# A change to a kernel

A Trainium2 kernel in raw Bass. Each change is traced through the code before it is run; then its result is given, and at the end why.

## The inputs

The reference program's inputs, by name, type and shape:

~~~text
x: float32 [8, 256, 256]
ctx_768: float32 [8, 77, 192]
L0_xattn_Wq: float32 [256, 256]
L0_xattn_bq: float32 [256]
L0_xattn_Wk: float32 [192, 256]
L0_xattn_bk: float32 [256]
L0_xattn_Wv: float32 [192, 256]
L0_xattn_bv: float32 [256]
L0_xattn_Wo: float32 [256, 256]
L0_xattn_bo: float32 [256]
L0_ffn_router_w: float32 [256, 8]
L0_ffn_router_b: float32 [8]
L0_ffn_expert_w: float32 [8, 256, 256]
L0_ffn_expert_b: float32 [8, 256]
~~~

## The kernel

This version passes the check below. Parts that the changes do not touch are left out, as marked.

~~~python
from contextlib import ExitStack
import numpy as np
import concourse.bass as bass
from concourse import mybir
ALU = mybir.AluOpType
ACT = mybir.ActivationFunctionType
F32 = mybir.dt.float32
BF16 = mybir.dt.bfloat16
AX_X = mybir.AxisListType.X
P = 128
TWO_BF16_ONES = float(np.array([0x3F803F80], np.uint32).view(np.float32)[0])
def xattn_moe_kernel(nc, x, ctx_in, wq, bq, wk, bk, wv, bv, wo, bo, router_w, router_b, expert_w, expert_b, out):
    B, SQ, DM = x.shape
    _, SK, DC = ctx_in.shape
    NE = router_w.shape[1]
    HEADS = 16
    DH = DM // HEADS
    C = DM // P
    HC = P // DH
    T = SQ // P
    NT = B * T
    CC = 2
    DCC = DC // CC
    U = HEADS // 2
    HB = B // 2
    EPS = 1e-5
    QBLK, KBLK = (0, 0, 0, 1, 1, 2), (0, 1, 2, 0, 1, 0)
    NBLK = len(QBLK)
    QRING = 4
    SCALE = DH ** -0.5
    assert DM == 256 and SQ == 256 and T == 2 and C == 2 and B % 2 == 0
    x_v = x.rearrange("b (p i) d -> b p i d", i=T)
    out_v = out.rearrange("b (p i) d -> b p i d", i=T)
    q_dram = nc.dram_tensor("q_parts", (B, 3, DM, SQ), BF16, kind="Internal").ap()
    k_dram = nc.dram_tensor("k_parts", (3, DM, B * SK), BF16, kind="Internal").ap()
    with ExitStack() as ctx:
        def sb(name, shape, dt=F32):
            return ctx.enter_context(nc.sbuf_tensor(name, shape, dt))
        def sem(name):
            return ctx.enter_context(nc.semaphore(name))
        NBANK = 4
        bank = [ctx.enter_context(nc.psum_tensor(f"bank{i}", [P, 512], F32)) for i in range(NBANK)]
        s_ps = [ctx.enter_context(nc.psum_tensor(f"s_ps{i}", [P, 512], F32)) for i in range(2)]
        pv_ps = [ctx.enter_context(nc.psum_tensor(f"pv_ps{i}", [P, 512], F32)) for i in range(2)]
        ident = sb("ident", [P, P])
        identb = sb("identb", [P, P], BF16)
        iota_e = sb("iota_e", [P, NE])
        minus_half = sb("minus_half", [P, T])
        wq_sb = sb("wq_sb", [P, C, DM])
        wk_sb = sb("wk_sb", [DCC, CC, DM])
        wv_sb = sb("wv_sb", [DCC, CC, DM])
        wo_sb = sb("wo_sb", [P, C, DM])
        wr_sb = sb("wr_sb", [P, C, NE])
        we_sb = sb("we_sb", [P, C, NE, DM])
# ... lines 55 to 61 left out
        be_sb = sb("be_sb", [P, NE, DM])
        ctx_sb = sb("ctx_sb", [SK, B, DC])
        ctxT = sb("ctxT", [DCC, CC, B * SK])
        KROWS = NBLK * DH + 2
        kT = sb("kT", [P, C, B * SK])
        kr = sb("kr", [P, C, B * SK])
        kpart = sb("kpart", [P, 3, C, B * SK], BF16)
        kst = sb("kst", [KROWS, HEADS, B * SK], BF16)
        q32 = sb("q32", [P, C, SQ])
        qr = sb("qr", [P, C, SQ])
# ... lines 72 to 74 left out
        x_sb = sb("x_sb", [P, B, T, DM])
# ... lines 76 to 88 left out
        stats2 = sb("stats2", [P, B, T, 6])
        mv2 = sb("mv2", [P, B, T, 2])
        rstd2 = sb("rstd2", [P, B, T])
        xn2 = sb("xn2", [P, T, DM])
        xn2T = sb("xn2T", [P, C, B * SQ])
        lg = sb("lg", [P, NT, NE])
        lgm = sb("lgm", [P, NT, NE])
        elg = sb("elg", [P, NT, NE])
        lmx = sb("lmx", [P, NT])
        idx = sb("idx", [P, NT])
        cand = sb("cand", [P, NT, NE])
        gate = sb("gate", [P, NT])
        ohg = sb("ohg", [P, NT, NE])
        names = ("zeroed ident sel vaug_z vaug_set kst_ones probs_z wq wk wv bcol ctx wo bo router we be bqs bvb "
                 "ctxT ctxT_sb kT kT_sb kh kr km kl kwr krd xT xT_sb q q_sb qh qr qm ql nmrow "
                 "v v_sb bn1 ag1 var1 rstd1 xn1 bvo bo2 xbias mx smax nmh nml nm nm_sb "
                 "scores exp pv pv_sb oT rec onorm aT aT_sb wo_ps x2 bn2 ag2 var2 rstd2 xn2 x2T x2T_sb "
                 "lg_ps lg rt elg ffn acc out").split()
        S = {n: sem("s_" + n) for n in names}
        s_qwr = [sem(f"s_qwr{i}") for i in range(2)]
        s_qrd = [sem(f"s_qrd{i}") for i in range(QRING)]
        s_xload = [sem(f"s_xload{b}") for b in range(B)]
        FRONT, MAXI, BACK = 3, 1, -1
        STEPS = range(-FRONT, B + 2)
        def valid(b):
            return 0 <= b < B
        def jobs_at(step, u):
            m, f, k = step + MAXI, step + FRONT, step + BACK
            plan = {
                0: [("x2T", k - 1, 0), ("mx", m, 0), ("mx", m, 1), ("mx", m, 2)],
                1: [("mx", m, 3), ("mx", m, 4)],
                2: [("oT", k, 0), ("oT", k, 1), ("lg", k - 1, 0)],
                3: [("mx", m, 5), ("mx", m, 6), ("mx", m, 7)],
                4: [("aT", k, 0), ("v", f, 0)],
                5: [("nm", m, 0), ("wo", k, 0)],
                6: [("xT", f, 0)] + ([("bvo", step + 2, 0)] if step == -2 else []),
                7: [("q", f, 0)],
            }[u]
            return [j for j in plan if valid(j[1])]
        order = [j for step in STEPS for u in range(U) for j in jobs_at(step, u)]
        bank_of = {j: bank[n % NBANK] for n, j in enumerate(order)}
        before = {j: (order[n - NBANK] if n >= NBANK else None) for n, j in enumerate(order)}
        def freed_by(job):
            kind, b, k = job
            return {"mx": (S["smax"], 8 * b + k + 1), "nm": (S["nm_sb"], b + 1), "wo": (S["x2"], b + 1),
                    "x2T": (S["x2T_sb"], b + 1), "lg": (S["lg"], b + 1), "oT": (S["onorm"], T * b + k + 1),
                    "aT": (S["aT_sb"], b + 1), "xT": (S["xT_sb"], b + 1), "q": (S["q_sb"], C * (b + 1)),
                    "v": (S["v_sb"], b + 1), "bvo": (S["bo2"], 1)}[kind]
        block = ctx.enter_context(nc.Block())
        @block.sync
        def _(sp):
            sp.dma_start(x_sb[:, 0], x_v[0]).then_inc(s_xload[0], 16)
            sp.dma_start(wq_sb[:], wq.rearrange("(c p) n -> p c n", p=P)).then_inc(S["wq"], 16)
            for b in range(1, 4):
                sp.dma_start(x_sb[:, b], x_v[b]).then_inc(s_xload[b], 16)
            sp.dma_start(wo_sb[:], wo.rearrange("(c p) n -> p c n", p=P)).then_inc(S["wo"], 16)
            sp.dma_start(bo_sb[:], bo.unsqueeze(0).broadcast_to([P, DM])).then_inc(S["bo"], 16)
            sp.wait_ge(S["kl"], 1)
            sp.dma_start(k_dram.rearrange("t (c p) k -> p t c k", p=P), kpart[:]).then_inc(S["kwr"], 16)
            sp.wait_ge(S["kwr"], 16)
            for i, part in enumerate(KBLK):
                sp.dma_start(kst[i * DH:(i + 1) * DH],
                             k_dram[part].rearrange("(h d) k -> d h k", d=DH)).then_inc(S["krd"], 16)
            for b in range(4, B):
                sp.dma_start(x_sb[:, b], x_v[b]).then_inc(s_xload[b], 16)
            for step in STEPS:
                m, f = step + MAXI, step + FRONT
                if valid(m):
                    sp.wait_ge(S["nm_sb"], m + 1)
                    if m >= QRING:
                        sp.wait_ge(S["scores"], U * (m - QRING + 1))
                    for a in range(2):
                        sp.dma_start(qst[NBLK * DH + a:NBLK * DH + a + 1, m % QRING],
                                     nmaxT[a * HEADS:(a + 1) * HEADS, :]).then_inc(S["nmrow"], 16)
                if valid(f):
                    sp.wait_ge(S["ql"], f + 1)
                    sp.dma_start(q_dram[f].rearrange("t (c p) s -> p t c s", p=P), qpart[:, f % 2]).then_inc(s_qwr[f % 2], 16)
                    if f >= QRING:
                        sp.wait_ge(S["scores"], U * (f - QRING + 1))
                    sp.wait_ge(s_qwr[f % 2], 16 * (f // 2 + 1))
                    for i, part in enumerate(QBLK):
                        sp.dma_start(qst[i * DH:(i + 1) * DH, f % QRING],
                                     q_dram[f, part].rearrange("(h d) s -> d h s", d=DH)).then_inc(s_qrd[f % QRING], 16)
                if step == 0:
                    for c in range(C):
                        sp.dma_start(we_sb[:, c], expert_w[:, c * P:(c + 1) * P, :].rearrange("e p n -> p e n")).then_inc(S["we"], 16)
                    sp.dma_start(be_sb[:].rearrange("p e n -> p (e n)"),
                                 expert_b.rearrange("e n -> (e n)").unsqueeze(0).broadcast_to([P, NE * DM])).then_inc(S["be"], 16)
            for b in range(B):
                sp.wait_ge(S["acc"], 2 * NE * T * (b + 1))
                sp.dma_start(out_v[b], x_sb[:, b]).then_inc(S["out"], 16)
            sp.wait_ge(S["out"], 16 * B)
        @block.gpsimd
        def _(pool):
            g = nc.gpsimd
            g.memset(ident[:], 0.0).then_inc(S["zeroed"], 1)
            g.memset(identb[:], 0.0).then_inc(S["zeroed"], 1)
            g.memset(minus_half[:], -0.5).then_inc(S["zeroed"], 1)
            pool.wait_ge(S["zeroed"], 3)
            for m in (ident, identb):
                g.affine_select(out=m[:], in_=m[:], compare_op=ALU.not_equal, fill=1.0, base=0,
                                pattern=[[-1, P]], channel_multiplier=1).then_inc(S["ident"], 1)
            g.iota(iota_e[:], pattern=[[1, NE]], base=0, channel_multiplier=0,
                   allow_small_or_imprecise_dtypes=True).then_inc(S["ident"], 1)
            def norm1(b):
                pool.wait_ge(S["var1"], b + 1)
                g.tensor_tensor(rstd[:, b, :], mv[:, b, :, 1], minus_half[:], ALU.pow).then_inc(S["rstd1"], 1)
                pool.wait_ge(S["rstd1"], b + 1)
                if b >= 1:
                    pool.wait_ge(S["xT"], b)
                for i in range(T):
                    g.tensor_scalar(xn[:, i], x_sb[:, b, i], mv[:, b, i, 0:1], rstd[:, b, i:i + 1],
                                    ALU.add, ALU.mult).then_inc(S["xn1"], 1)
            norm1(0)
            g.memset(vaug[:], 0.0).then_inc(S["vaug_z"], 1)
            pool.wait_ge(S["vaug_z"], 1)
            g.memset(vaug[:, :, :, DH:DH + 1], 1.0).then_inc(S["vaug_set"], 1)
            for step in STEPS:
                k, f = step + BACK, step + FRONT
                if step >= 0 and valid(step):
                    pool.wait_ge(S["bo2"], 1)
                    pool.wait_ge(S["xn1"], T * (step + 1))
                    g.tensor_tensor(x_sb[:, step], x_sb[:, step], bo_sb[:].unsqueeze(1).broadcast_to([P, T, DM]),
                                    ALU.add).then_inc(S["xbias"], 1)
                if valid(k):
                    pool.wait_ge(S["var2"], k + 1)
                    g.tensor_tensor(rstd2[:, k, :], mv2[:, k, :, 1], minus_half[:], ALU.pow).then_inc(S["rstd2"], 1)
                    pool.wait_ge(S["rstd2"], k + 1)
                    if k >= 1:
                        pool.wait_ge(S["x2T"], k)
                    for i in range(T):
                        g.tensor_scalar(xn2[:, i], x_sb[:, k, i], mv2[:, k, i, 0:1], rstd2[:, k, i:i + 1],
                                        ALU.add, ALU.mult).then_inc(S["xn2"], 1)
                if valid(f):
                    pool.wait_ge(S["qm"], f + 1)
                    g.tensor_tensor(qpart[:, f % 2, 2], qr[:], qpart[:, f % 2, 1], ALU.subtract).then_inc(S["ql"], 1)
                if valid(f + 1):
                    norm1(f + 1)
        @block.scalar
        def _(act):
            a = nc.scalar
            act.dma_start(ctx_sb[:], ctx_in.rearrange("b s d -> s b d")).then_inc(S["ctx"], 16)
            act.dma_start(wk_sb[:], wk.rearrange("(c p) n -> p c n", p=DCC)).then_inc(S["wk"], 16)
            for bias, bias_sb in ((bk, bk_sb), (bq, bq_sb), (bv, bv_sb)):
                act.dma_start(bias_sb[:], bias.rearrange("(c p) -> p c", p=P),
                              allow_slow_non_contiguous=True).then_inc(S["bcol"], 16)
            act.dma_start(wv_sb[:], wv.rearrange("(c p) n -> p c n", p=DCC)).then_inc(S["wv"], 16)
            act.dma_start(wr_sb[:], router_w.rearrange("(c p) n -> p c n", p=P)).then_inc(S["router"], 16)
# ... lines 237 to 254 left out
            def take_xT(b):
                act.wait_ge(S["xT"], b + 1)
                if b >= 1:
                    act.wait_ge(S["q"], b)
                a.copy(xnT[:].rearrange("p c s -> p (c s)"), bank_of["xT", b, 0][:]).then_inc(S["xT_sb"], 1)
# ... lines 260 to 281 left out
            def take_pv(b, half):
                act.wait_ge(S["pv"], 4 * b + 2 * half + 2)
                if b >= 1:
                    act.wait_ge(S["oT"], T * b)
                a.copy(rawT[:, 2 * half:2 * half + 2, :].rearrange("p q s -> p (q s)"), pv_ps[half][:]).then_inc(S["pv_sb"], 1)
            def take_aT(b):
                act.wait_ge(S["aT"], b + 1)
                if b >= 1:
                    act.wait_ge(S["wo_ps"], b)
                a.copy(attnT[:].rearrange("p c s -> p (c s)"), bank_of["aT", b, 0][:]).then_inc(S["aT_sb"], 1)
            def take_x2T(b):
                act.wait_ge(S["x2T"], b + 1)
                a.copy(xn2T[:, :, b * SQ:(b + 1) * SQ],
                       bank_of["x2T", b, 0][:].rearrange("p (c s) -> p c s", c=C)).then_inc(S["x2T_sb"], 1)
            for step in STEPS:
                m, f, k = step + MAXI, step + FRONT, step + BACK
                for u in range(U):
                    if valid(step):
# ... lines 300 to 305 left out
                        a.activation(probs[0:SK, n % 4].rearrange("p r s -> p (r s)"), s_ps[n % 2][0:SK, :],
                                     ACT.Exp).then_inc(S["exp"], 1)
                    if u == 0 and valid(k):
                        take_pv(k, 1)
                    if u == 0 and valid(k - 1):
                        take_x2T(k - 1)
                    if u == 4:
                        if valid(step):
# ... lines 314 to 321 left out
                        take_xT(f)
                    if u == 7 and valid(f):
                        take_q(f)
            act.wait_ge(S["rt"], 2)
            a.activation(elg[:], lgm[:], ACT.Exp).then_inc(S["elg"], 1)
        @block.vector
        def _(dve):
            v = nc.vector
            def moments(b, stats_, mv_, n):
                for i in range(T):
                    v.bn_stats(stats_[:, b, i, :], x_sb[:, b, i, :]).then_inc(S["bn" + n], 1)
                for i in range(T):
                    dve.wait_ge(S["bn" + n], T * b + i + 1)
# ... lines 335 to 338 left out
            def first_moments(b):
                dve.wait_ge(s_xload[b], 16)
                moments(b, stats, mv, "1")
            def key_parts():
                dve.wait_ge(S["kh"], 1)
                v.tensor_tensor(kr[:], kT[:], kpart[:, 0], ALU.subtract).then_inc(S["kr"], 1)
                dve.wait_ge(S["kr"], 1)
                v.tensor_copy(kpart[:, 1], kr[:]).then_inc(S["km"], 1)
                dve.wait_ge(S["km"], 1)
                v.tensor_tensor(kpart[:, 2], kr[:], kpart[:, 1], ALU.subtract).then_inc(S["kl"], 1)
            def query_parts(b):
                dve.wait_ge(S["qh"], b + 1)
                if b >= 1:
                    dve.wait_ge(S["ql"], b)
                v.tensor_tensor(qr[:], q32[:], qpart[:, b % 2, 0], ALU.subtract).then_inc(S["qr"], 1)
                dve.wait_ge(S["qr"], b + 1)
                v.tensor_copy(qpart[:, b % 2, 1], qr[:]).then_inc(S["qm"], 1)
            def maxima(b, parts):
                for k in parts:
                    i, grp = k // 4, k % 4
                    dve.wait_ge(S["mx"], 8 * b + k + 1)
                    if b >= 1 and k == 0:
                        dve.wait_ge(S["nml"], b)
                    v.tensor_reduce(smax[:, i, 4 * grp:4 * grp + 4],
                                    bank_of["mx", b, k][:, 0:4 * SK].rearrange("p (h k) -> p h k", k=SK),
                                    AX_X, ALU.max).then_inc(S["smax"], 1)
# ... lines 365 to 385 left out
            def residual(b):
                dve.wait_ge(S["wo_ps"], b + 1)
                dve.wait_ge(S["xbias"], b + 1)
                v.tensor_tensor(x_sb[:, b], bank_of["wo", b, 0][:].rearrange("p (i d) -> p i d", i=T),
                                x_sb[:, b], ALU.add).then_inc(S["x2"], 1)
                dve.wait_ge(S["x2"], b + 1)
                moments(b, stats2, mv2, "2")
            def logits(b):
                dve.wait_ge(S["lg_ps"], b + 1)
                v.tensor_tensor(lg[:, T * b:T * b + T],
                                bank_of["lg", b, 0][:, 0:T * NE].rearrange("p (i e) -> p i e", i=T),
                                br_sb[:].unsqueeze(1).broadcast_to([P, T, NE]), ALU.add).then_inc(S["lg"], 1)
            first_moments(0)
            v.memset(probs[64:P], 0.0).then_inc(S["probs_z"], 1)
            v.memset(kst[NBLK * DH:KROWS].rearrange("p h k -> p (h k)").bitcast(F32), TWO_BF16_ONES).then_inc(S["kst_ones"], 1)
            for step in STEPS:
                m, f, k = step + MAXI, step + FRONT, step + BACK
                if valid(m):
                    maxima(m, range(0, 5))
                if valid(k):
                    divide(k)
                if valid(k - 1):
                    if k == 1:
                        dve.wait_ge(S["router"], 32)
                    logits(k - 1)
                if valid(m):
                    maxima(m, range(5, 8))
                    neg_max(m)
                if valid(k):
                    residual(k)
                if f == 0:
                    key_parts()
                if valid(f):
                    query_parts(f)
                if valid(f + 1):
                    first_moments(f + 1)
                if step == -2:
                    dve.wait_ge(S["bvo"], 1)
                    dve.wait_ge(S["bo"], 16)
                    v.tensor_tensor(bo_sb[:], bank_of["bvo", 0, 0][:, 0:DM], bo_sb[:], ALU.add).then_inc(S["bo2"], 1)
            dve.wait_ge(S["lg"], B)
            dve.wait_ge(S["ident"], 3)
            v.tensor_reduce(lmx[:], lg[:], AX_X, ALU.max).then_inc(S["rt"], 1)
            dve.wait_ge(S["rt"], 1)
            v.tensor_tensor(lgm[:], lg[:], lmx[:].unsqueeze(2).broadcast_to([P, NT, NE]), ALU.subtract).then_inc(S["rt"], 1)
            dve.wait_ge(S["rt"], 2)
            v.tensor_scalar(cand[:], lgm[:], 0.0, float(NE), ALU.is_lt, ALU.mult).then_inc(S["rt"], 1)
            dve.wait_ge(S["rt"], 3)
            v.tensor_tensor(cand[:], cand[:], iota_e[:].unsqueeze(1).broadcast_to([P, NT, NE]), ALU.add).then_inc(S["rt"], 1)
            dve.wait_ge(S["rt"], 4)
            v.tensor_reduce(idx[:], cand[:], AX_X, ALU.min).then_inc(S["rt"], 1)
            dve.wait_ge(S["rt"], 5)
            v.tensor_tensor(ohg[:], cand[:], idx[:].unsqueeze(2).broadcast_to([P, NT, NE]), ALU.is_equal).then_inc(S["rt"], 1)
            dve.wait_ge(S["elg"], 1)
            v.tensor_reduce(gate[:], elg[:], AX_X, ALU.add).then_inc(S["rt"], 1)
            dve.wait_ge(S["rt"], 7)
            v.reciprocal(gate[:], gate[:]).then_inc(S["rt"], 1)
            dve.wait_ge(S["rt"], 8)
            v.tensor_tensor(ohg[:], ohg[:], gate[:].unsqueeze(2).broadcast_to([P, NT, NE]), ALU.mult).then_inc(S["rt"], 1)
            dve.wait_ge(S["rt"], 9)
            dve.wait_ge(S["be"], 16)
            n = 0
            for t in range(NT):
                y = x_sb[:, t // T, t % T, :]
                for e in range(NE):
                    if n:
                        dve.wait_ge(S["acc"], n)
                    v.scalar_tensor_tensor(out=y, in0=be_sb[:, e, :], scalar=ohg[:, t, e:e + 1], in1=y,
                                           op0=ALU.mult, op1=ALU.add).then_inc(S["acc"], 1)
                    n += 1
                    g = (NE // 2) * t + e // 2
                    dve.wait_ge(S["ffn"], g + 1)
                    dve.wait_ge(S["acc"], n)
                    v.scalar_tensor_tensor(out=y, in0=bank[g % NBANK][:, (e % 2) * DM:(e % 2 + 1) * DM],
                                           scalar=ohg[:, t, e:e + 1], in1=y,
                                           op0=ALU.mult, op1=ALU.add).then_inc(S["acc"], 1)
                    n += 1
        @block.tensor
        def _(pe):
# ... lines 465 to 486 left out
            def job(j):
# ... lines 488 to 548 left out
                elif kind == "x2T":
                    pe.wait_ge(S["xn2"], T * (b + 1))
                    for c in range(C):
                        for i in range(T):
                            last = transpose(dst[:, c * SQ + i * P:c * SQ + (i + 1) * P],
                                             xn2[:, i, c * P:(c + 1) * P], ident[:])
                    last.then_inc(S["x2T"], 1)
                else:
                    pe.wait_ge(S["x2T_sb"], b + 1)
                    for i in range(T):
                        for c in range(C):
                            last = m_(dst[:, i * NE:(i + 1) * NE], xn2T[:, c, b * SQ + i * P:b * SQ + (i + 1) * P],
                                      wr_sb[:, c, :], start=(c == 0), stop=(c == C - 1))
                    last.then_inc(S["lg_ps"], 1)
            def scores(b, u):
                n = U * b + u
                if n >= 2:
                    pe.wait_ge(S["exp"], n - 1)
                if u == 0:
                    pe.wait_ge(S["nmrow"], 32 * (b + 1))
                for r in range(2):
                    last = m_(s_ps[n % 2][0:SK, r * SQ:(r + 1) * SQ], kst[:, 2 * u + r, b * SK:(b + 1) * SK],
                              qst[:, b % QRING, 2 * u + r, :], start=True, stop=True)
                last.then_inc(S["scores"], 1)
            def weighted(g):
                b, q = g // 4, g % 4
                pe.wait_ge(S["exp"], 2 * g + 2)
                if g >= 4:
                    pe.wait_ge(S["pv_sb"], g // 2 - 1)
                for j in range(4):
                    last = m_(pv_ps[q // 2][32 * j:32 * j + 32, (q % 2) * SQ:(q % 2 + 1) * SQ], vaug[:, b, 4 * q + j, :],
                              probs[:, (2 * g + j // 2) % 4, j % 2, :], start=True, stop=True)
                last.then_inc(S["pv"], 1)
            for step in STEPS:
                if step == -MAXI:
                    pe.wait_ge(S["krd"], 16 * NBLK)
                if step == 0:
                    pe.wait_ge(S["kst_ones"], 1)
                    pe.wait_ge(S["router"], 32)
                for u in range(U):
                    if valid(step):
# ... lines 590 to 592 left out
                        weighted(g)
                    for j in jobs_at(step, u):
                        job(j)
            pe.wait_ge(S["we"], 16 * C)
            for n in range(1, NBANK + 1):
                pe.wait_ge(*freed_by(order[-n]))
            for t in range(NT):
                for e2 in range(NE // 2):
                    g = (NE // 2) * t + e2
                    if g >= NBANK:
                        pe.wait_ge(S["acc"], 4 * (g - NBANK) + 4)
                    for c in range(C):
                        last = m_(bank[g % NBANK][:], xn2T[:, c, t * P:(t + 1) * P],
                                  we_sb[:, c, 2 * e2:2 * e2 + 2, :].rearrange("p e n -> p (e n)"),
                                  start=(c == 0), stop=(c == C - 1))
                    last.then_inc(S["ffn"], 1)
_INS = ['x', 'ctx_768', 'L0_xattn_Wq', 'L0_xattn_bq', 'L0_xattn_Wk', 'L0_xattn_bk', 'L0_xattn_Wv', 'L0_xattn_bv',
        'L0_xattn_Wo', 'L0_xattn_bo', 'L0_ffn_router_w', 'L0_ffn_router_b', 'L0_ffn_expert_w', 'L0_ffn_expert_b']
_OUTS = [((8, 256, 256), 'float32')]
def kernel(**inputs):
# ... lines 613 to 618 left out
    for name in _INS:
        a = _np.ascontiguousarray(inputs[name])
        arrays[f"in_{name}_dram"] = a
        args.append(nc.dram_tensor(f"in_{name}_dram", a.shape, _mybir.dt.from_np(a.dtype), kind="ExternalInput").ap())
    for i, (shape, dtype) in enumerate(_OUTS):
        dt = _mybir.dt.from_np(_np.dtype(dtype))
        args.append(nc.dram_tensor(f"out_{i}_dram", shape, dt, kind="ExternalOutput").ap())
# ... lines 626 to 630 left out
~~~

## The check

Each version is built for the chip and then run in the instruction-level simulator with its race detector on. The run must end, and the outputs must be finite and agree with the reference within bounds. A version can fail by a data race, a semaphore race, a deadlock, NaN or inf, wrong values, a read of memory that it has not written, or a refusal by the build. The simulator fills memory that was never written with NaN and refuses most reads of bytes that still belong to an earlier tile.

## Change 1, to the kernel above

~~~diff
--- before.py
+++ after.py
@@ -6,6 +6,8 @@
 ACT = mybir.ActivationFunctionType
 F32 = mybir.dt.float32
 BF16 = mybir.dt.bfloat16
+I32 = mybir.dt.int32
+U32 = mybir.dt.uint32
 AX_X = mybir.AxisListType.X
 P = 128
 TWO_BF16_ONES = float(np.array([0x3F803F80], np.uint32).view(np.float32)[0])
@@ -28,10 +30,16 @@
     NBLK = len(QBLK)
     QRING = 4
     SCALE = DH ** -0.5
+    RB = B - 2
+    RT = RB * T
+    ST = RT + NE - 1
+    XRING, YRING = 6, 4
     assert DM == 256 and SQ == 256 and T == 2 and C == 2 and B % 2 == 0
     x_v = x.rearrange("b (p i) d -> b p i d", i=T)
     out_v = out.rearrange("b (p i) d -> b p i d", i=T)
     q_dram = nc.dram_tensor("q_parts", (B, 3, DM, SQ), BF16, kind="Internal").ap()
+    sorted_x = nc.dram_tensor("sorted_x", (ST * P, DM), F32, kind="Internal").ap()
+    sorted_y = nc.dram_tensor("sorted_y", (ST * P, DM), F32, kind="Internal").ap()
     k_dram = nc.dram_tensor("k_parts", (3, DM, B * SK), BF16, kind="Internal").ap()
     with ExitStack() as ctx:
         def sb(name, shape, dt=F32):
@@ -46,6 +54,11 @@
         identb = sb("identb", [P, P], BF16)
         iota_e = sb("iota_e", [P, NE])
         minus_half = sb("minus_half", [P, T])
+        before_me = sb("before_me", [P, P], BF16)
+        all_ones = sb("all_ones", [P, P], BF16)
+        upto = sb("upto", [P, NE, NE])
+        iota_t = sb("iota_t", [P, ST])
+        iota_rows = sb("iota_rows", [P, RT])
         wq_sb = sb("wq_sb", [P, C, DM])
         wk_sb = sb("wk_sb", [DCC, CC, DM])
         wv_sb = sb("wv_sb", [DCC, CC, DM])
@@ -89,8 +102,8 @@
         stats2 = sb("stats2", [P, B, T, 6])
         mv2 = sb("mv2", [P, B, T, 2])
         rstd2 = sb("rstd2", [P, B, T])
-        xn2 = sb("xn2", [P, T, DM])
-        xn2T = sb("xn2T", [P, C, B * SQ])
+        xn2 = sb("xn2", [P, B, T, DM])
+        xn2T = sb("xn2T", [P, C, 2, SQ])
         lg = sb("lg", [P, NT, NE])
         lgm = sb("lgm", [P, NT, NE])
         elg = sb("elg", [P, NT, NE])
@@ -99,14 +112,34 @@
         cand = sb("cand", [P, NT, NE])
         gate = sb("gate", [P, NT])
         ohg = sb("ohg", [P, NT, NE])
+        oh = sb("oh", [P, RT + 1, NE], BF16)
+        over = sb("over", [P, NE, RT])
+        tiles_of = sb("tiles_of", [P, NE])
+        prefix = sb("prefix", [P, NE, NE])
+        end_tile = sb("end_tile", [P, NE])
+        start_tile = sb("start_tile", [P, NE])
+        row_e = sb("row_e", [P, RT, NE])
+        row_f = sb("row_f", [P, RT])
+        row = sb("row", [P, RT], I32)
+        past = sb("past", [1, ST, NE])
+        exp_f = sb("exp_f", [1, ST])
+        exp_of = sb("exp_of", [1, ST], I32)
+        zeros = kr[:, 0, 0:DM]
+        xs = [kpart[:].rearrange("p t c k -> p (t c k)").bitcast(F32)[:, n * DM:(n + 1) * DM] for n in range(XRING)]
+        ys = [kT[:].rearrange("p c k -> p (c k)")[:, n * DM:(n + 1) * DM] for n in range(YRING)]
+        xsT = [qr[:, n] for n in range(2)]
         names = ("zeroed ident sel vaug_z vaug_set kst_ones probs_z wq wk wv bcol ctx wo bo router we be bqs bvb "
                  "ctxT ctxT_sb kT kT_sb kh kr km kl kwr krd xT xT_sb q q_sb qh qr qm ql nmrow "
                  "v v_sb bn1 ag1 var1 rstd1 xn1 bvo bo2 xbias mx smax nmh nml nm nm_sb "
                  "scores exp pv pv_sb oT rec onorm aT aT_sb wo_ps x2 bn2 ag2 var2 rstd2 xn2 x2T x2T_sb "
-                 "lg_ps lg rt elg ffn acc out").split()
+                 "lg_ps lg rt elg ffn acc out "
+                 "sort_c oh_z zeros zfill rank sortd st exp_of scattered xsT xsT_sb y y_sb gated comb").split()
         S = {n: sem("s_" + n) for n in names}
         s_qwr = [sem(f"s_qwr{i}") for i in range(2)]
         s_qrd = [sem(f"s_qrd{i}") for i in range(QRING)]
+        s_xs = [sem(f"s_xs{i}") for i in range(XRING)]
+        s_ys = [sem(f"s_ys{i}") for i in range(YRING)]
+        s_back = [sem(f"s_back{b}") for b in range(RB)]
         s_xload = [sem(f"s_xload{b}") for b in range(B)]
         FRONT, MAXI, BACK = 3, 1, -1
         STEPS = range(-FRONT, B + 2)
@@ -115,16 +148,23 @@
         def jobs_at(step, u):
             m, f, k = step + MAXI, step + FRONT, step + BACK
             plan = {
-                0: [("x2T", k - 1, 0), ("mx", m, 0), ("mx", m, 1), ("mx", m, 2)],
+                0: [("x2T", k - 1, 0)] * (step < B) + [("mx", m, 0), ("mx", m, 1), ("mx", m, 2)],
                 1: [("mx", m, 3), ("mx", m, 4)],
-                2: [("oT", k, 0), ("oT", k, 1), ("lg", k - 1, 0)],
+                2: [("oT", k, 0), ("oT", k, 1)] + [("lg", k - 1, 0)] * (step < B),
                 3: [("mx", m, 5), ("mx", m, 6), ("mx", m, 7)],
-                4: [("aT", k, 0), ("v", f, 0)],
+                4: [("aT", k, 0), ("v", f, 0)] + [("rank", 0, 0)] * (step == RB + 1),
                 5: [("nm", m, 0), ("wo", k, 0)],
                 6: [("xT", f, 0)] + ([("bvo", step + 2, 0)] if step == -2 else []),
                 7: [("q", f, 0)],
             }[u]
+            plan = plan + {(B, 7): [("x2T", B - 2, 0)], (B + 1, 0): [("lg", B - 2, 0)], (B + 1, 1): [("x2T", B - 1, 0)],
+                     (B + 1, 3): [("lg", B - 1, 0)]}.get((step, u), [])
             return [j for j in plan if valid(j[1])]
+        def sorted_at(step, u):
+            if step < B:
+                return range(0)
+            first = {B: (0, 0, 0, 0, 1, 2, 4, 6, 9), B + 1: (9, 11, 13, 15, 17, ST, ST, ST, ST)}[step]
+            return range(first[u], first[u + 1])
         order = [j for step in STEPS for u in range(U) for j in jobs_at(step, u)]
         bank_of = {j: bank[n % NBANK] for n, j in enumerate(order)}
         before = {j: (order[n - NBANK] if n >= NBANK else None) for n, j in enumerate(order)}
@@ -133,7 +173,8 @@
             return {"mx": (S["smax"], 8 * b + k + 1), "nm": (S["nm_sb"], b + 1), "wo": (S["x2"], b + 1),
                     "x2T": (S["x2T_sb"], b + 1), "lg": (S["lg"], b + 1), "oT": (S["onorm"], T * b + k + 1),
                     "aT": (S["aT_sb"], b + 1), "xT": (S["xT_sb"], b + 1), "q": (S["q_sb"], C * (b + 1)),
-                    "v": (S["v_sb"], b + 1), "bvo": (S["bo2"], 1)}[kind]
+                    "v": (S["v_sb"], b + 1), "rank": (S["sortd"], 5),
+                    "bvo": (S["bo2"], 1)}[kind]
         block = ctx.enter_context(nc.Block())
         @block.sync
         def _(sp):
@@ -174,8 +215,25 @@
                         sp.dma_start(we_sb[:, c], expert_w[:, c * P:(c + 1) * P, :].rearrange("e p n -> p e n")).then_inc(S["we"], 16)
                     sp.dma_start(be_sb[:].rearrange("p e n -> p (e n)"),
                                  expert_b.rearrange("e n -> (e n)").unsqueeze(0).broadcast_to([P, NE * DM])).then_inc(S["be"], 16)
+                if step == 2:
+                    sp.wait_ge(S["zeros"], 1)
+                    sp.dma_start(sorted_x.rearrange("(t p) d -> p t d", p=P),
+                                 zeros.unsqueeze(1).broadcast_to([P, ST, DM])).then_inc(S["zfill"], 16)
+            sp.wait_ge(S["scattered"], 16 * RT)
+            for n in range(ST + XRING - 1):
+                if n < ST:
+                    if n >= XRING:
+                        sp.wait_ge(S["xsT"], n - XRING + 1)
+                    sp.dma_start(xs[n % XRING], sorted_x[n * P:(n + 1) * P, :]).then_inc(s_xs[n % XRING], 16)
+                m = n - XRING + 1
+                if m >= 0:
+                    sp.wait_ge(S["y_sb"], m + 1)
+                    sp.dma_start(sorted_y[m * P:(m + 1) * P, :], ys[m % YRING]).then_inc(s_ys[m % YRING], 16)
             for b in range(B):
-                sp.wait_ge(S["acc"], 2 * NE * T * (b + 1))
+                if b < RB:
+                    sp.wait_ge(S["comb"], b + 1)
+                else:
+                    sp.wait_ge(S["acc"], 2 * NE * T * (b - RB + 1))
                 sp.dma_start(out_v[b], x_sb[:, b]).then_inc(S["out"], 16)
             sp.wait_ge(S["out"], 16 * B)
         @block.gpsimd
@@ -190,6 +248,19 @@
                                 pattern=[[-1, P]], channel_multiplier=1).then_inc(S["ident"], 1)
             g.iota(iota_e[:], pattern=[[1, NE]], base=0, channel_multiplier=0,
                    allow_small_or_imprecise_dtypes=True).then_inc(S["ident"], 1)
+            g.memset(before_me[:], 1.0).then_inc(S["sort_c"], 1)
+            g.memset(all_ones[:], 1.0).then_inc(S["sort_c"], 1)
+            g.memset(upto[:], 1.0).then_inc(S["sort_c"], 1)
+            g.memset(oh[:], 0.0).then_inc(S["oh_z"], 1)
+            g.iota(iota_t[:], pattern=[[1, ST]], base=0, channel_multiplier=0,
+                   allow_small_or_imprecise_dtypes=True).then_inc(S["sort_c"], 1)
+            g.iota(iota_rows[:], pattern=[[P, RT]], base=0, channel_multiplier=0,
+                   allow_small_or_imprecise_dtypes=True).then_inc(S["sort_c"], 1)
+            pool.wait_ge(S["sort_c"], 5)
+            g.affine_select(out=before_me[:], in_=before_me[:], compare_op=ALU.is_gt, fill=0.0, base=0,
+                            pattern=[[1, P]], channel_multiplier=-1).then_inc(S["sort_c"], 1)
+            g.affine_select(out=upto[:], in_=upto[:], compare_op=ALU.is_ge, fill=0.0, base=0,
+                            pattern=[[1, NE], [-1, NE]], channel_multiplier=0).then_inc(S["sort_c"], 1)
             def norm1(b):
                 pool.wait_ge(S["var1"], b + 1)
                 g.tensor_tensor(rstd[:, b, :], mv[:, b, :, 1], minus_half[:], ALU.pow).then_inc(S["rstd1"], 1)
@@ -210,20 +281,34 @@
                     pool.wait_ge(S["xn1"], T * (step + 1))
                     g.tensor_tensor(x_sb[:, step], x_sb[:, step], bo_sb[:].unsqueeze(1).broadcast_to([P, T, DM]),
                                     ALU.add).then_inc(S["xbias"], 1)
+                if step == RB + 1:
+                    pool.wait_ge(S["sortd"], 7)
+                    pool.wait_ge(S["zfill"], 16)
+                    pool.wait_ge(S["xn2"], RT)
+                    for t in range(RT):
+                        g.indirect_dma_start(sorted_x[:, :], bass.IndirectOffsetOnAxis(ap=row[:, t:t + 1].bitcast(U32), axis=0),
+                                             xn2[:, t // T, t % T], None).then_inc(S["scattered"], 16)
                 if valid(k):
                     pool.wait_ge(S["var2"], k + 1)
                     g.tensor_tensor(rstd2[:, k, :], mv2[:, k, :, 1], minus_half[:], ALU.pow).then_inc(S["rstd2"], 1)
                     pool.wait_ge(S["rstd2"], k + 1)
-                    if k >= 1:
-                        pool.wait_ge(S["x2T"], k)
                     for i in range(T):
-                        g.tensor_scalar(xn2[:, i], x_sb[:, k, i], mv2[:, k, i, 0:1], rstd2[:, k, i:i + 1],
+                        g.tensor_scalar(xn2[:, k, i], x_sb[:, k, i], mv2[:, k, i, 0:1], rstd2[:, k, i:i + 1],
                                         ALU.add, ALU.mult).then_inc(S["xn2"], 1)
                 if valid(f):
                     pool.wait_ge(S["qm"], f + 1)
                     g.tensor_tensor(qpart[:, f % 2, 2], qr[:], qpart[:, f % 2, 1], ALU.subtract).then_inc(S["ql"], 1)
                 if valid(f + 1):
                     norm1(f + 1)
+            for n in range(YRING):
+                pool.wait_ge(s_ys[n], 16 * len(range(n, ST, YRING)))
+            pool.wait_ge(S["scattered"], 16 * RT)
+            for t in range(RT):
+                g.indirect_dma_start(xn2[:, t // T, t % T], None, sorted_y[:, :],
+                                     bass.IndirectOffsetOnAxis(ap=row[:, t:t + 1].bitcast(U32), axis=0)).then_inc(s_back[t // T], 16)
+            for b in range(RB):
+                pool.wait_ge(S["gated"], T * (b + 1))
+                g.tensor_tensor(x_sb[:, b], x_sb[:, b], xn2[:, b], ALU.add).then_inc(S["comb"], 1)
         @block.scalar
         def _(act):
             a = nc.scalar
@@ -291,8 +376,18 @@
                 a.copy(attnT[:].rearrange("p c s -> p (c s)"), bank_of["aT", b, 0][:]).then_inc(S["aT_sb"], 1)
             def take_x2T(b):
                 act.wait_ge(S["x2T"], b + 1)
-                a.copy(xn2T[:, :, b * SQ:(b + 1) * SQ],
+                if b >= 2:
+                    act.wait_ge(S["lg_ps"], b - 1)
+                a.copy(xn2T[:, :, b % 2, :],
                        bank_of["x2T", b, 0][:].rearrange("p (c s) -> p c s", c=C)).then_inc(S["x2T_sb"], 1)
+            def take_xsT(n):
+                act.wait_ge(S["xsT"], n + 1)
+                if n >= 2:
+                    act.wait_ge(S["y"], n - 1)
+                a.copy(xsT[n % 2], s_ps[n % 2][:, 0:DM]).then_inc(S["xsT_sb"], 1)
+            def exp_logits(t0, t1):
+                act.wait_ge(S["rt"], 2 if t0 == 0 else 11)
+                a.activation(elg[:, t0:t1], lgm[:, t0:t1], ACT.Exp).then_inc(S["elg"], 1)
             for step in STEPS:
                 m, f, k = step + MAXI, step + FRONT, step + BACK
                 for u in range(U):
@@ -307,7 +402,7 @@
                                      ACT.Exp).then_inc(S["exp"], 1)
                     if u == 0 and valid(k):
                         take_pv(k, 1)
-                    if u == 0 and valid(k - 1):
+                    if u == 0 and valid(k - 1) and step < B:
                         take_x2T(k - 1)
                     if u == 4:
                         if valid(step):
@@ -322,8 +417,22 @@
                         take_xT(f)
                     if u == 7 and valid(f):
                         take_q(f)
-            act.wait_ge(S["rt"], 2)
-            a.activation(elg[:], lgm[:], ACT.Exp).then_inc(S["elg"], 1)
+                    if step == RB + 1 and u == 6:
+                        exp_logits(0, RT)
+                    if (step, u) == (B, 7):
+                        take_x2T(B - 2)
+                    if (step, u) == (B + 1, 1):
+                        take_x2T(B - 1)
+                    for n in sorted_at(step, u):
+                        if n == 0:
+                            take_xsT(0)
+                        if n + 1 < ST:
+                            take_xsT(n + 1)
+            exp_logits(RT, NT)
+            act.wait_ge(S["rt"], 9)
+            for t in range(RT):
+                act.wait_ge(s_back[t // T], 16 * T)
+                a.mul(xn2[:, t // T, t % T], xn2[:, t // T, t % T], gate[:, t:t + 1]).then_inc(S["gated"], 1)
         @block.vector
         def _(dve):
             v = nc.vector
@@ -395,6 +504,69 @@
                 v.tensor_tensor(lg[:, T * b:T * b + T],
                                 bank_of["lg", b, 0][:, 0:T * NE].rearrange("p (i e) -> p i e", i=T),
                                 br_sb[:].unsqueeze(1).broadcast_to([P, T, NE]), ALU.add).then_inc(S["lg"], 1)
+            def route(t0, t1, r):
+                n = t1 - t0
+                dve.wait_ge(S["lg"], t1 // T)
+                dve.wait_ge(S["ident"], 3)
+                v.tensor_reduce(lmx[:, t0:t1], lg[:, t0:t1], AX_X, ALU.max).then_inc(S["rt"], 1)
+                dve.wait_ge(S["rt"], r + 1)
+                v.tensor_tensor(lgm[:, t0:t1], lg[:, t0:t1], lmx[:, t0:t1].unsqueeze(2).broadcast_to([P, n, NE]),
+                                ALU.subtract).then_inc(S["rt"], 1)
+                dve.wait_ge(S["rt"], r + 2)
+                v.tensor_scalar(cand[:, t0:t1], lgm[:, t0:t1], 0.0, float(NE), ALU.is_lt, ALU.mult).then_inc(S["rt"], 1)
+                dve.wait_ge(S["rt"], r + 3)
+                v.tensor_tensor(cand[:, t0:t1], cand[:, t0:t1], iota_e[:].unsqueeze(1).broadcast_to([P, n, NE]),
+                                ALU.add).then_inc(S["rt"], 1)
+                dve.wait_ge(S["rt"], r + 4)
+                v.tensor_reduce(idx[:, t0:t1], cand[:, t0:t1], AX_X, ALU.min).then_inc(S["rt"], 1)
+                dve.wait_ge(S["rt"], r + 5)
+                v.tensor_tensor(ohg[:, t0:t1], cand[:, t0:t1], idx[:, t0:t1].unsqueeze(2).broadcast_to([P, n, NE]),
+                                ALU.is_equal).then_inc(S["rt"], 1)
+                dve.wait_ge(S["rt"], r + 6)
+            def gates(t0, t1, r):
+                dve.wait_ge(S["elg"], 1 if t0 == 0 else 2)
+                v.tensor_reduce(gate[:, t0:t1], elg[:, t0:t1], AX_X, ALU.add).then_inc(S["rt"], 1)
+                dve.wait_ge(S["rt"], r + 7 + (t0 == 0))
+                v.reciprocal(gate[:, t0:t1], gate[:, t0:t1]).then_inc(S["rt"], 1)
+            def sort():
+                dve.wait_ge(S["oh_z"], 1)
+                dve.wait_ge(S["sort_c"], 7)
+                v.tensor_copy(oh[:, 0:RT], ohg[:, 0:RT]).then_inc(S["rt"], 1)
+                dve.wait_ge(S["rank"], 1)
+                rank = bank_of["rank", 0, 0][:, 0:(RT + 1) * NE].rearrange("p (t e) -> p t e", e=NE)
+                v.tensor_tensor(over[:], rank[:, RT].unsqueeze(2).broadcast_to([P, NE, RT]),
+                                iota_rows[:].unsqueeze(1).broadcast_to([P, NE, RT]), ALU.is_gt).then_inc(S["sortd"], 1)
+                dve.wait_ge(S["sortd"], 1)
+                v.tensor_reduce(tiles_of[:], over[:], AX_X, ALU.add).then_inc(S["sortd"], 1)
+                dve.wait_ge(S["sortd"], 2)
+                v.tensor_tensor(prefix[:], tiles_of[:].unsqueeze(1).broadcast_to([P, NE, NE]), upto[:],
+                                ALU.mult).then_inc(S["sortd"], 1)
+                dve.wait_ge(S["sortd"], 3)
+                v.tensor_reduce(end_tile[:], prefix[:], AX_X, ALU.add).then_inc(S["sortd"], 1)
+                dve.wait_ge(S["sortd"], 4)
+                v.tensor_tensor(start_tile[:], end_tile[:], tiles_of[:], ALU.subtract).then_inc(S["st"], 1)
+                dve.wait_ge(S["st"], 1)
+                v.scalar_tensor_tensor(out=row_e[:], in0=start_tile[:].unsqueeze(1).broadcast_to([P, RT, NE]),
+                                       scalar=float(P), in1=rank[:, 0:RT], op0=ALU.mult, op1=ALU.add).then_inc(S["sortd"], 1)
+                dve.wait_ge(S["sortd"], 5)
+                v.tensor_tensor(row_e[:], row_e[:], ohg[:, 0:RT], ALU.mult).then_inc(S["st"], 1)
+                dve.wait_ge(S["st"], 2)
+                v.tensor_reduce(row_f[:], row_e[:], AX_X, ALU.add).then_inc(S["sortd"], 1)
+                dve.wait_ge(S["sortd"], 6)
+                v.tensor_copy(row[:], row_f[:]).then_inc(S["sortd"], 1)
+                v.tensor_tensor(past[:], iota_t[0:1].unsqueeze(2).broadcast_to([1, ST, NE]),
+                                end_tile[0:1].unsqueeze(1).broadcast_to([1, ST, NE]), ALU.is_ge).then_inc(S["st"], 1)
+                dve.wait_ge(S["st"], 3)
+                v.tensor_reduce(exp_f[:], past[:], AX_X, ALU.add).then_inc(S["st"], 1)
+                dve.wait_ge(S["st"], 4)
+                v.tensor_scalar(exp_of[:], exp_f[:], float(NE - 1), None, ALU.min).then_inc(S["exp_of"], 1)
+            def take_y(n):
+                e = v.value_load(exp_of[0:1, n:n + 1], min_val=0, max_val=NE - 1)
+                if n >= YRING:
+                    dve.wait_ge(s_ys[n % YRING], 16 * (n // YRING))
+                dve.wait_ge(S["y"], n + 1)
+                v.tensor_tensor(ys[n % YRING].unsqueeze(1), pv_ps[n % 2][:, 0:DM].unsqueeze(1),
+                                be_sb[:, bass.ds(e, 1), :], ALU.add).then_inc(S["y_sb"], 1)
             first_moments(0)
             v.memset(probs[64:P], 0.0).then_inc(S["probs_z"], 1)
             v.memset(kst[NBLK * DH:KROWS].rearrange("p h k -> p (h k)").bitcast(F32), TWO_BF16_ONES).then_inc(S["kst_ones"], 1)
@@ -404,17 +576,42 @@
                     maxima(m, range(0, 5))
                 if valid(k):
                     divide(k)
-                if valid(k - 1):
+                if valid(k - 1) and step < B:
                     if k == 1:
                         dve.wait_ge(S["router"], 32)
                     logits(k - 1)
                 if valid(m):
                     maxima(m, range(5, 8))
                     neg_max(m)
+                if step == RB + 1:
+                    route(0, RT, 0)
+                    sort()
+                if step == B:
+                    dve.wait_ge(S["be"], 16)
+                    dve.wait_ge(S["exp_of"], 1)
+                    for u in range(6):
+                        for n in sorted_at(step, u):
+                            take_y(n)
                 if valid(k):
                     residual(k)
+                if step == RB + 1:
+                    gates(0, RT, 0)
+                if step == B:
+                    for u in range(6, U):
+                        for n in sorted_at(step, u):
+                            take_y(n)
+                if step == B + 1:
+                    for u in range(U):
+                        if u == 0:
+                            logits(B - 2)
+                        if u == 3:
+                            logits(B - 1)
+                        for n in sorted_at(step, u):
+                            take_y(n)
                 if f == 0:
                     key_parts()
+                    dve.wait_ge(S["kl"], 1)
+                    v.memset(zeros, 0.0).then_inc(S["zeros"], 1)
                 if valid(f):
                     query_parts(f)
                 if valid(f + 1):
@@ -423,29 +620,14 @@
                     dve.wait_ge(S["bvo"], 1)
                     dve.wait_ge(S["bo"], 16)
                     v.tensor_tensor(bo_sb[:], bank_of["bvo", 0, 0][:, 0:DM], bo_sb[:], ALU.add).then_inc(S["bo2"], 1)
-            dve.wait_ge(S["lg"], B)
-            dve.wait_ge(S["ident"], 3)
-            v.tensor_reduce(lmx[:], lg[:], AX_X, ALU.max).then_inc(S["rt"], 1)
-            dve.wait_ge(S["rt"], 1)
-            v.tensor_tensor(lgm[:], lg[:], lmx[:].unsqueeze(2).broadcast_to([P, NT, NE]), ALU.subtract).then_inc(S["rt"], 1)
-            dve.wait_ge(S["rt"], 2)
-            v.tensor_scalar(cand[:], lgm[:], 0.0, float(NE), ALU.is_lt, ALU.mult).then_inc(S["rt"], 1)
-            dve.wait_ge(S["rt"], 3)
-            v.tensor_tensor(cand[:], cand[:], iota_e[:].unsqueeze(1).broadcast_to([P, NT, NE]), ALU.add).then_inc(S["rt"], 1)
-            dve.wait_ge(S["rt"], 4)
-            v.tensor_reduce(idx[:], cand[:], AX_X, ALU.min).then_inc(S["rt"], 1)
-            dve.wait_ge(S["rt"], 5)
-            v.tensor_tensor(ohg[:], cand[:], idx[:].unsqueeze(2).broadcast_to([P, NT, NE]), ALU.is_equal).then_inc(S["rt"], 1)
-            dve.wait_ge(S["elg"], 1)
-            v.tensor_reduce(gate[:], elg[:], AX_X, ALU.add).then_inc(S["rt"], 1)
-            dve.wait_ge(S["rt"], 7)
-            v.reciprocal(gate[:], gate[:]).then_inc(S["rt"], 1)
-            dve.wait_ge(S["rt"], 8)
-            v.tensor_tensor(ohg[:], ohg[:], gate[:].unsqueeze(2).broadcast_to([P, NT, NE]), ALU.mult).then_inc(S["rt"], 1)
-            dve.wait_ge(S["rt"], 9)
-            dve.wait_ge(S["be"], 16)
+            route(RT, NT, 9)
+            gates(RT, NT, 9)
+            dve.wait_ge(S["rt"], 17)
+            v.tensor_tensor(ohg[:, RT:NT], ohg[:, RT:NT], gate[:, RT:NT].unsqueeze(2).broadcast_to([P, NT - RT, NE]),
+                            ALU.mult).then_inc(S["rt"], 1)
+            dve.wait_ge(S["rt"], 18)
             n = 0
-            for t in range(NT):
+            for t in range(RT, NT):
                 y = x_sb[:, t // T, t % T, :]
                 for e in range(NE):
                     if n:
@@ -453,7 +635,7 @@
                     v.scalar_tensor_tensor(out=y, in0=be_sb[:, e, :], scalar=ohg[:, t, e:e + 1], in1=y,
                                            op0=ALU.mult, op1=ALU.add).then_inc(S["acc"], 1)
                     n += 1
-                    g = (NE // 2) * t + e // 2
+                    g = (NE // 2) * (t - RT) + e // 2
                     dve.wait_ge(S["ffn"], g + 1)
                     dve.wait_ge(S["acc"], n)
                     v.scalar_tensor_tensor(out=y, in0=bank[g % NBANK][:, (e % 2) * DM:(e % 2 + 1) * DM],
@@ -551,13 +733,20 @@
                     for c in range(C):
                         for i in range(T):
                             last = transpose(dst[:, c * SQ + i * P:c * SQ + (i + 1) * P],
-                                             xn2[:, i, c * P:(c + 1) * P], ident[:])
+                                             xn2[:, b, i, c * P:(c + 1) * P], ident[:])
                     last.then_inc(S["x2T"], 1)
+                elif kind == "rank":
+                    pe.wait_ge(S["rt"], 7)
+                    m_(dst[:, 0:(RT + 1) * NE], before_me[:], oh[:].rearrange("p t e -> p (t e)"), start=True, stop=False)
+                    for t in range(RT):
+                        last = m_(dst[:, (t + 1) * NE:(RT + 1) * NE], all_ones[:],
+                                  oh[:, t].unsqueeze(1).broadcast_to([P, RT - t, NE]), start=False, stop=(t == RT - 1))
+                    last.then_inc(S["rank"], 1)
                 else:
                     pe.wait_ge(S["x2T_sb"], b + 1)
                     for i in range(T):
                         for c in range(C):
-                            last = m_(dst[:, i * NE:(i + 1) * NE], xn2T[:, c, b * SQ + i * P:b * SQ + (i + 1) * P],
+                            last = m_(dst[:, i * NE:(i + 1) * NE], xn2T[:, c, b % 2, i * P:(i + 1) * P],
                                       wr_sb[:, c, :], start=(c == 0), stop=(c == C - 1))
                     last.then_inc(S["lg_ps"], 1)
             def scores(b, u):
@@ -579,6 +768,23 @@
                     last = m_(pv_ps[q // 2][32 * j:32 * j + 32, (q % 2) * SQ:(q % 2 + 1) * SQ], vaug[:, b, 4 * q + j, :],
                               probs[:, (2 * g + j // 2) % 4, j % 2, :], start=True, stop=True)
                 last.then_inc(S["pv"], 1)
+            def turn(n):
+                pe.wait_ge(s_xs[n % XRING], 16 * (n // XRING + 1))
+                if n >= 2:
+                    pe.wait_ge(S["xsT_sb"], n - 1)
+                for c in range(C):
+                    last = transpose(s_ps[n % 2][:, c * P:(c + 1) * P],
+                                     xs[n % XRING][:, c * P:(c + 1) * P], ident[:])
+                last.then_inc(S["xsT"], 1)
+            def expert(n):
+                e = nc.tensor.value_load(exp_of[0:1, n:n + 1], min_val=0, max_val=NE - 1)
+                pe.wait_ge(S["xsT_sb"], n + 1)
+                if n >= 2:
+                    pe.wait_ge(S["y_sb"], n - 1)
+                for c in range(C):
+                    last = m_(pv_ps[n % 2][:, 0:DM], xsT[n % 2][:, c * P:(c + 1) * P],
+                              we_sb[:, c, bass.ds(e, 1), :], start=(c == 0), stop=(c == C - 1))
+                last.then_inc(S["y"], 1)
             for step in STEPS:
                 if step == -MAXI:
                     pe.wait_ge(S["krd"], 16 * NBLK)
@@ -593,16 +799,24 @@
                         weighted(g)
                     for j in jobs_at(step, u):
                         job(j)
-            pe.wait_ge(S["we"], 16 * C)
+                    for n in sorted_at(step, u):
+                        if n == 0:
+                            pe.wait_ge(S["we"], 16 * C)
+                            pe.wait_ge(S["exp_of"], 1)
+                            pe.wait_ge(S["pv_sb"], 2 * B)
+                            turn(0)
+                        if n + 1 < ST:
+                            turn(n + 1)
+                        expert(n)
             for n in range(1, NBANK + 1):
                 pe.wait_ge(*freed_by(order[-n]))
-            for t in range(NT):
+            for t in range(RT, NT):
                 for e2 in range(NE // 2):
-                    g = (NE // 2) * t + e2
+                    g = (NE // 2) * (t - RT) + e2
                     if g >= NBANK:
                         pe.wait_ge(S["acc"], 4 * (g - NBANK) + 4)
                     for c in range(C):
-                        last = m_(bank[g % NBANK][:], xn2T[:, c, t * P:(t + 1) * P],
+                        last = m_(bank[g % NBANK][:], xn2T[:, c, t // T % 2, t % T * P:(t % T + 1) * P],
                                   we_sb[:, c, 2 * e2:2 * e2 + 2, :].rearrange("p e n -> p (e n)"),
                                   start=(c == 0), stop=(c == C - 1))
                     last.then_inc(S["ffn"], 1)
~~~

### Trace

1. Hunks in order.
 - Constants: `RB = B - 2` = 6, `RT` = 12, `ST = RT + NE - 1`, `XRING` 6, `YRING` 4; I32 and U32.
 - DRAM `sorted_x`, `sorted_y`, each (ST*128, 256) F32.
 - New sort tensors; `xn2` gains a batch axis; `xn2T` shrinks to two slots; `zeros`, `xs`, `ys`, `xsT` alias `kr`, `kpart`, `kT`, `qr`.
 - 15 named semaphores plus rings of 6, 4 and 6.
 - `jobs_at` moves the last x2T/lg jobs and adds "rank"; `sorted_at`; `freed_by`.
 - SP: zero fill, xs loads, ys stores, output waits.
 - Pool: constants, scatter, gather, `comb`; the x2T wait is removed.
 - Act: `take_xsT`, split `exp_logits`, gating multiply.
 - DVE: `route`, `gates`, `sort`, `take_y`; `zeros` memset.
 - PE: `rank`, `turn`, `expert`; the dense tail covers t = 12..15 only.

2. Sizes. The schedule's bound 17 before `ST` fits NE = 8, so ST = 19 is used below. Does the list cover every tile? Step 8 gives 0; 1; 2-3; 4-5; 6-8 at u = 3..7. Step 9 gives 9-10; 11-12; 13-14; 15-16; 17-18. All 19 occur once. Rows needed are the sum of ceil(count/128), at most 12 + 7 = 19 tiles.

3. Do the aliases fit? `4 * SK` fits one bank, and take SK = 77 for illustration: B*SK = 616. `kpart` is 3696 bf16 = 1848 F32 against 1536 for six slots; `kT` is 1232 F32 against 1024. `qr[:, n]` is 256 F32 and `kr[:, 0, 0:DM]` fits in 616. SBUF growth: `xn2` +14336 bytes, `xn2T` -12288, the rest under 4 KiB; growth is small and the whole total cannot be formed with lines missing. Semaphores come to 79 + 14 + 31 = 124, against the 256 on the core, of which some are reserved.

4. Is alias memory still in use when overwritten? `zeros` is written after `dve.wait_ge(S["kl"], 1)`, the last printed read of `kr`. `kpart` was drained by `sp.wait_ge(S["kwr"], 16)`. The mx job's operands are left out, but every mx job ends at step 6, before rank at (7, 4). The Trainium skill says matmuls complete in program order; hence rank, `sortd`, `scattered` and the xs loads follow them. `ys` is first written after `y` >= 1, later still. `qr` is last read by the `ql` subtraction; SP waited `ql` >= 8 at step 4 before any xs load, and `take_xsT` waits for that load's transpose.

5. Routing counts. `route(0, RT, 0)` leaves rt = 6, the `oh` copy makes 7, `gates` makes 8 and 9. Its wait is `r + 7 + 1` = 8, right after the reduction. The second route starts at r = 9: 10..15; the reduction gives 16 and its wait is 16; the reciprocal 17, the product 18. Act waits 2 and 11, both `lgm` writes; the multiply waits rt 9, the first reciprocal. All match.

6. Rank values. `before_me` keeps 1 where column - partition > 0, so lhsT.T @ oh counts earlier partitions. For t = 0 the all-ones matmul adds tile 0 to columns 8:104, for t = 11 tile 11 to 96:104. Column group 12 of `oh` is the zeroed one and becomes the total. Only the first matmul has start. Does a later one overwrite? The first covers 0:104 and sets its bits; the Trainium skill's PSUM page has matmuls without the first flag add where the bit is set. Counts closes correctly.

7. Sort values. `over` counts totals > 128*t, which is the ceiling. `upto[i, j]` is 1 for j <= i, giving inclusive ends; subtraction gives starts. `row` = 128*start + rank under the one-hot: unique and below 2432. `exp_of` counts ends at or before the tile, clipped to 7. Dependent writes: sortd 1-4, st 1, sortd 5, st 2, sortd 6, 7, st 3, 4, each waited on before its reader. `past` reads `end_tile`, covered by sortd 4. Only one input of `over` and of `row_e` is PSUM. `freed_by` rank = sortd 5 is the last PSUM read.

8. Can step 7 lock? Pool blocks on sortd 7 before its k = 6 normalisation. Sort needs rank, which needs PE through x2T(5), lg(5), oT(6), aT(6). x2T(5) needs `xn2` 12, issued by Pool at step 6; onorm(6) comes from `divide(6)`, earlier on DVE in step 7. `residual(6)` follows sort and needs wo(6), which follows rank on PE. Rank's own input rt 7 is before DVE's rank wait. No cycle in the printed lines.

9. Steps 8 and 9. The PE order tail is oT(7,0), oT(7,1), aT(7), wo(7), x2T(6), lg(6), x2T(7), lg(7). Bank predecessors are lg(5), aT(6), rank, wo(6), oT(7,0), oT(7,1), aT(7), wo(7). The last needs x2 = 8, produced by `residual(7)` in step 8. DVE takes y 0..3 first; expert 3 is at u = 5 after wo(7), whose aT_sb needs only `divide(7)`, before the takes. Could lg(7) wait behind DVE? DVE calls `logits(7)` at u = 3, matching PE's (9, 3). x2T(7) needs xn2 = 16, from Pool step 8 after `residual(7)`.

10. Ring trips. n = 0: PE waits `we`, `exp_of`, pv_sb 16, then turns 0 and 1. Act copies 0 and 1; expert 0 waits xsT_sb 1. n = 9: turn(10) waits xsT_sb 9, expert 9 waits xsT_sb 10 and y_sb 8; Act's copy 10 waits y 9. n = 18 makes no turn. SP: iteration 5 loads tile 5 and stores tile 0 after y_sb 1; iteration 6 waits xsT 1 before slot 0 is refilled. DVE's n = 4 waits s_ys[0] = 16; store 4 is issued only after that take. Neither ring lets two trips share a semaphore wait. pv_sb 16 also implies all earlier `exp` reads of s_ps finished.

11. The removed `x2T` wait: batches now have separate `xn2` regions. Does the gather overwrite a live one? Pool waits every s_ys total (5, 5, 5, 4 stores) and `scattered` 192; those stores follow experts after x2T(0..5). The multiply waits both gathers, `s_back` 32; `comb` waits `gated` 2(b+1); output waits `comb`. Good ordering from end to end.

12. `xn2T` slot: `take_x2T(7)` waits lg_ps 6, i.e. lg(5), slot 1's previous reader. The dense tail reads slots 0 and 1 as batches 6 and 7, with `g` and `acc` counted from zero; SP's output counts agree.

13. DRAM. Zero fill is complete before scatter (`zfill` 16), scatter before loads (192). The twelve scatters share one semaphore, but only the total is waited for. They are mutually unordered; rows are unique by step 7, as the Trainium skill's DMA page requires within one DMA. A detector that charged each scatter with all of `sorted_x` would object; the code itself has no byte overlap.

14. Legality. `value_load` runs 19 times on PE and on DVE, after `exp_of`; register supply is unknown. `we_sb[:, c, bass.ds(e, 1), :]` and the broadcast `oh` are rank-3 moving operands against rank-2 outputs of equal count. `a.mul` uses a [P, 1] scale, which ScalarE accepts. `take_y` shapes agree as [P, 1, 256].

15. Forecast. No printed line yields a fault. The riskiest new access is the indirect scatter into `sorted_x`, closed by `pool.wait_ge(S["zfill"], 16)` and SP's `sp.wait_ge(S["scattered"], 16 * RT)`. Residual doubt lies in how the detector treats the scatters and how the builder treats dynamic slices. A pass is expected.

Verdict before the run: it passes the check (chance of passing: 75 in 100).

### Result

The version passed the check.

## Why change 1 passed

A near version failed with a data race:

~~~text
RaceCondition: Single-core race (core 0)
READ(lg) without proper synchronization with prior op WRITE(lg) which is DVE instruction #227, but this READ is only synchronized with DVE instructions through #225.
Prior Instruction I-1503 : DVE TensorTensor wait:S[s_lg_ps]>=6 out=[dt.float32@lg_set+80:[[128, 128], [1, 16]]] in=[dt.float32@bank2_set:[[512, 128], [1, 16]], dt.float32@br_sb_set:[[8, 128], [0, 2], [1, 8]]] op=AluOpType.add  update:S[s_lg]++1
Current Instruction I-1504 : DVE TensorReduce out=[dt.float32@lmx_set:[[16, 128], [1, 12]]] in=[dt.float32@lg_set:[[128, 128], [8, 12], [1, 8]]] op=AluOpType.max axis=AxisListType.X  update:S[s_rt]++1
~~~

From that version to this one (the hunks that bear on the fault; 6 others are left out):

~~~diff
--- before.py
+++ after.py
@@ -507,4 +507,6 @@
             def route(t0, t1, r):
                 n = t1 - t0
+                dve.wait_ge(S["lg"], t1 // T)
+                dve.wait_ge(S["ident"], 3)
                 v.tensor_reduce(lmx[:, t0:t1], lg[:, t0:t1], AX_X, ALU.max).then_inc(S["rt"], 1)
                 dve.wait_ge(S["rt"], r + 1)
~~~

The change moves routing of the first six batches into step 7 as `route(0, RT, 0)`, directly behind `logits(k - 1)` on the same DVE queue. Its first instruction reduces `lg[:, 0:12]`, and `logits(5)` has just written tiles 10 and 11.

Queue order does not cover this. The Trainium skill's VectorE page says the drain after each op does not make a same-engine read-after-write safe and that a semaphore does. The passing version has that wait in `route`: `dve.wait_ge(S["lg"], t1 // T)`, which is 12 // 2 = 6, the count that `logits(5)` brings. For the second call it is 16 // 2 = 8.

The near version's `route` lacked that line and `dve.wait_ge(S["ident"], 3)`. Its message names this pair. The write I-1503 waits on `s_lg_ps` >= 6 and starts at `lg_set+80`, which is 10 tiles of 8 experts, so it is `logits(5)`. The read I-1504 covers `[8, 12], [1, 8]` into `lmx`, the first reduction. It is synchronized only through DVE #225, while the write is #227. The old tail held the same protection as `dve.wait_ge(S["lg"], B)`, which the change removed and `route` restores.

On a chip. No chip run of this version is shown, and a pass in the simulator leaves that open.

The trace in hindsight. The forecast was right, but no step tested the place where the near version broke. Step 5 counts only `rt` and `elg`-side waits; the `lg` wait at the head of `route`, and the removed `dve.wait_ge(S["lg"], B)`, go unmentioned. Step 15 names the scatter as riskiest instead. Steps 4, 7, 8 and 10 carry much of the rest.

The recount agrees: 124 semaphores, 19 tiles, `rt` 9 then 18, stores 5, 5, 5, 4.

Step 4 rests on left-out mx operands; steps 8 and 9 partly on the left-out `divide`. The result settles, for the checker, step 15's doubts about the scatters and the dynamic slices, and step 14's about registers.

To carry over. When a change moves a consumer right behind its producer on the VectorE queue and deletes the block that held the old wait, check that the first read of each moved stage waits on the last write's semaphore count.
